# A change to a kernel

A Trainium2 kernel in raw Bass. Each change is traced through the code before it is run; then its result is given, and at the end why.

## The inputs

The reference program's inputs, by name, type and shape:

~~~text
L0_attn_hidden_states: float32 [8, 256, 256]
L0_attn_Wq: float32 [2048, 256]
L0_attn_Wk: float32 [2048, 256]
L0_attn_Wv: float32 [2048, 256]
L0_attn_Wg: float32 [2048, 256]
L0_attn_Wo: float32 [256, 2048]
L0_attn_Ws1: float32 [16, 256]
L0_attn_Ws2: float32 [1024, 16]
L0_attn_bs2: float32 [1024]
L0_attn_g_norm_weight: float32 [128]
L0_ffn_gate_W_packed: int32 [2048, 128]
L0_ffn_gate_scales: float32 [2048, 8]
L0_ffn_up_W_packed: int32 [2048, 128]
L0_ffn_up_scales: float32 [2048, 8]
L0_ffn_down_W_packed: int32 [256, 1024]
L0_ffn_down_scales: float32 [256, 64]
~~~

## The kernel

This version passes the check below. Parts that the changes do not touch are left out, as marked.

~~~python
from contextlib import ExitStack
import numpy as np
import concourse.bass as bass
from concourse import mybir
F32 = mybir.dt.float32
F32R = mybir.dt.float32r
F16 = mybir.dt.float16
I32 = mybir.dt.int32
ALU = mybir.AluOpType
ACT = mybir.ActivationFunctionType
AX_X = mybir.AxisListType.X
P = 128
B, T, D = 8, 256, 256
H, DK, DV, M = 16, 128, 128, 64
# ... lines 15 to 17 left out
BP = B // 2
TOK = 2 * T
KT = D // P
NT = TOK // P
# ... lines 22 to 26 left out
STEPS = HP * BP
# ... lines 28 to 32 left out
def build(nc, x, w_qkvg, w_packed, w_scaled, w_slot, w_slot1, g_norm, rope_tab, out):
    with ExitStack() as ctx:
# ... lines 35 to 38 left out
        acc = sb("acc", [P, BP * NT, D])
        xh = sb("xh", [P, KT, B * T], F32R)
        xl = sb("xl", [P, KT, B * T], F32R)
        wqk = [sb(f"wqk_{s}", [P, KT, 512], F32R) for s in ("hi", "lo")]
        wvg = [sb(f"wvg_{s}", [P, KT, 512], F32R) for s in ("hi", "lo")]
        wgu = [sb(f"wgu_{s}", [P, KT, 512], F32R) for s in ("hi", "lo")]
        wod = [sb(f"wod_{s}", [P, 4, D], F32R) for s in ("hi", "lo")]
        raw = sb("raw", [P, KT * 1024])
# ... lines 47 to 51 left out
        h1 = sb("h1", [SLOT_K, BP, TOK], F32R)
# ... lines 53 to 56 left out
        ident = sb("ident", [P, P])
        esT = [sb(f"esT{i}", [P, TOK]) for i in range(2)]
        enzT = [sb(f"enzT{i}", [P, TOK]) for i in range(2)]
        esJ = sb("esJ", [P, NT, P])
# ... lines 61 to 64 left out
        vS = [sb(f"vS{i}", [P, NT, 256]) for i in range(2)]
        G = [sb(f"G{i}", [P, NT * 256]) for i in range(2)]
# ... lines 67 to 72 left out
        og = sb("og", [P, NT * 256])
# ... lines 74 to 87 left out
        bns = sb("bns", [P, NT, 6])
        mv = sb("mv", [P, NT, 2])
        bank = [ctx.enter_context(nc.psum_tensor(f"bank{i}", [P, 512], F32)) for i in range(8)]
        pj = bank[0:4]
        sc = bank[4:6]
        rg = bank[6:8]
        x_in = [sem(f"x_in{i}") for i in range(BP)]
# ... lines 95 to 99 left out
        vg_full, qk_full, ffn_full = sem("vg_full"), sem("qk_full"), sem("ffn_full")
        xT_full, h1_full = sem("xT_full"), sem("h1_full")
        ws2_hi = sem("ws2_hi")
        scales_set, out_w, gn_half = sem("scales_set"), sem("out_w"), sem("gn_half")
        A_off, W_off, v_ready, gtanh, p_ready, osq_done = (
            sem("A_off"), sem("W_off"), sem("v_ready"), sem("gtanh"), sem("p_ready"), sem("osq_done"))
        ogT_hi, ff_sq, ff_tanh, inter_hi = sem("ogT_hi"), sem("ff_sq"), sem("ff_tanh"), sem("inter_hi")
        swapped, es_ready, J_ready, w_hi = sem("swapped"), sem("es_ready"), sem("J_ready"), sem("w_hi")
        xh_done, h1_done, ws1_hi = sem("xh_done"), sem("h1_done"), sem("ws1_hi")
        A_diag, W_diag, G_ready, okz_done, mx_done = (
            sem("A_diag"), sem("W_diag"), sem("G_ready"), sem("okz_done"), sem("mx_done"))
        ssum_done, rs_done, rs2_done, ms_done, msn_done, mse_done, scal_done = (
            sem("ssum_done"), sem("rs_done"), sem("rs2_done"), sem("ms_done"), sem("msn_done"),
            sem("mse_done"), sem("scal_done"))
        og_done, ogT_lo, acc_done, qe_ready = sem("og_done"), sem("ogT_lo"), sem("acc_done"), sem("qe_ready")
        ff_arg, ff_gelu, inter_done = sem("ff_arg"), sem("ff_gelu"), sem("inter_done")
        cos_done, sin_done, clip_done, scan_done, enz_ready = (
            sem("cos_done"), sem("sin_done"), sem("clip_done"), sem("scan_done"), sem("enz_ready"))
        code_step = sem("code_step")
        ws2_lo, h1_lo = sem("ws2_lo"), sem("h1_lo")
        bn_done, mv_done, var_done, xn_done, xl_done = (
            sem("bn_done"), sem("mv_done"), sem("var_done"), sem("xn_done"), sem("xl_done"))
        mlp_w, down_w = sem("mlp_w"), sem("down_w")
        roped, sub_done, inter_lo, pow_done, w_lo = (
            sem("roped"), sem("sub_done"), sem("inter_lo"), sem("pow_done"), sem("w_lo"))
        const_set, consts, ws1_lo, xpow_done = sem("const_set"), sem("consts"), sem("ws1_lo"), sem("xpow_done")
        x_rows = x.rearrange("b (n p) d -> p (b n) d", p=P)
        out_rows = out.rearrange("b (n p) d -> p (b n) d", p=P)
# ... lines 128 to 134 stand in the diff
        def wait(eng, s, value):
            if not isinstance(value, int) or value > 0:
                eng.wait_ge(s, value)
        def tokens(bp, tile=None):
            return slice(bp * TOK, (bp + 1) * TOK) if tile is None else slice(
                bp * TOK + tile * P, bp * TOK + (tile + 1) * P)
        def sc_bank(bp, kind, i=0):
            return sc[(SC_STEP * bp + SC_SLOTS[kind][i]) % 2]
        def each_stage(eng, stage):
            for bp in range(BP):
                stage(0, bp, bp == 0, False)
            with eng.Fori(1, HP - 1) as hp:
                for bp in range(BP):
                    stage(hp, bp, False, False)
            for bp in range(BP):
                stage(HP - 1, bp, False, bp == BP - 1)
        def three(pe, dst, stat, mov, start, stop):
            pe.matmul(dst, stat[0], mov[0], start=start, stop=False)
# ... lines 153 to 156 left out
        def _(sp):
            for bp in range(BP):
                sp.dma_start(acc[:, bp * NT:(bp + 1) * NT, :],
                             x_rows[:, bp * NT:(bp + 1) * NT, :]).then_inc(x_in[bp], 16)
# ... lines 161 to 176 left out
            for bp in range(BP):
                sp.wait_ge(acc_done, 2 * ((HP - 1) * BP + bp + 1))
                sp.dma_start(out_rows[:, bp * NT:(bp + 1) * NT, :],
                             acc[:, bp * NT:(bp + 1) * NT, :]).then_inc(out_sent, 16)
            sp.wait_ge(out_sent, 16 * BP)
        @block.tensor
        def _(pe):
            def project_vg(n, bp, hp, i, free):
# ... lines 185 to 188 left out
                for k in range(KT):
                    mm = three(pe, pj[i][:, :], [a[:, k, tokens(bp, i)] for a in xhl],
                               [w[:, k, :] for w in wvg], k == 0, k == KT - 1)
                mm.then_inc(vg_full, 1)
            def project_qk(n, bp, hp, i):
                if i == 0:
                    wait(pe, w_lo, 4 * hp + W_QK + 1)
                pe.wait_ge(G_ready, 4 * n + i + 1)
                for k in range(KT):
                    mm = three(pe, pj[i][:, :], [w[:, k, i * P:(i + 1) * P] for w in wqk],
                               [a[:, k, tokens(bp)] for a in xhl], k == 0, k == KT - 1)
                mm.then_inc(qk_full, 1)
            def mlp_up(st, bp, hp, i):
# ... lines 202 to 205 left out
                for k in range(KT):
                    mm = three(pe, pj[i][:, :], [w[:, k, col:col + P] for w in wgu],
                               [a[:, k, tokens(bp)] for a in xhl], k == 0, k == KT - 1)
                mm.then_inc(ffn_full, 1)
            def slot_scores(n, bp, hp):
                if bp == 0:
                    pe.wait_ge(ws2_lo, 4 * hp + 4)
                pe.matmul(sc_bank((bp - 1) % BP, "S")[:, :] if n is not None else sc[1][:, :],
                          ws2[:, :], h1[:, bp, :], start=True, stop=True).then_inc(S_full, 1)
            def slot_transpose(dst, src):
                for i in range(NT):
                    mm = pe.transpose(dst[:, i * P:(i + 1) * P], src[:, i * P:(i + 1) * P], ident[:, :])
                mm.then_inc(E_full, 1)
# ... lines 219 to 228 left out
            def slot_reads(st):
                pe.wait_ge(A_off, 4 * st + 4)
                pe.wait_ge(J_ready, 2 * st + 1)
                for b in range(2):
                    for h in range(2):
                        a = At[2 * h + b]
                        c = b * 256 + h * M
                        pe.matmul(rg[0][:, c:c + M], a[:, 0, :], esJ[:, 2 * b, h * M:(h + 1) * M],
                                  start=True, stop=True)
                        c += P
                        pe.matmul(rg[0][:, c:c + M], a[:, 1, :], esJ[:, 2 * b, h * M:(h + 1) * M],
                                  start=True, stop=False)
                        mm = pe.matmul(rg[0][:, c:c + M], a[:, 2, :], esJ[:, 2 * b + 1, h * M:(h + 1) * M],
                                       start=False, stop=True)
                mm.then_inc(ok_full, 1)
# ... lines 244 to 251 left out
            def values(st, bp, b):
                for h in range(2):
                    pe.wait_ge(W_off, 4 * st + 2 * h + b + 1)
                    w = Wt[2 * h + b]
                    v0 = vS[bp % 2][:, 2 * b, h * DV:(h + 1) * DV]
                    v1 = vS[bp % 2][:, 2 * b + 1, h * DV:(h + 1) * DV]
                    c = h * DV
                    pe.matmul(rg[b][:, c:c + DV], w[:, 0, :], v0, start=True, stop=True)
                    c += 256
                    pe.matmul(rg[b][:, c:c + DV], w[:, 1, :], v0, start=True, stop=False)
                    mm = pe.matmul(rg[b][:, c:c + DV], w[:, 2, :], v1, start=False, stop=True)
                mm.then_inc(o_full, 1)
            def gated_transpose(done):
                pe.wait_ge(og_done, 2 * done)
                for h in range(2):
                    for i in range(NT):
                        mm = pe.transpose(rg[h][:, i * P:(i + 1) * P],
                                          og[:, i * 256 + h * DV:i * 256 + (h + 1) * DV], ident[:, :])
                    mm.then_inc(ogT_full, 1)
            def outputs(done, b, hp, free_okz):
                if b == 0:
                    pe.wait_ge(ogT_hi, 2 * done)
                    pe.wait_ge(ogT_lo, 2 * done)
                    pe.wait_ge(inter_lo, 2 * done)
                    wait(pe, w_lo, 4 * hp + W_OD + 1)
                elif free_okz is not None:
                    pe.wait_ge(okz_done, free_okz)
                for tt in range(2):
                    cols = slice((2 * b + tt) * P, (2 * b + tt + 1) * P)
                    for s in range(4):
                        src = ogT if s < 2 else inter
                        mm = three(pe, rg[1 - b][:, tt * D:(tt + 1) * D],
                                   [src[u][s % 2][:, cols] for u in range(2)],
                                   [w[:, s, :] for w in wod], s == 0, s == 3)
                mm.then_inc(out_full, 1)
# ... lines 287 to 297 stand in the diff
                pe.wait_ge(xh_done, KT * (bp + 1))
                for k in range(KT):
                    mm = three(pe, dst[:, :], [w[:, k, :] for w in ws1_s],
                               [a[:, k, tokens(bp)] for a in xhl], k == 0, k == KT - 1)
                mm.then_inc(h1_full, 1)
            pe.wait_ge(consts, 1)
            transpose_x(0)
# ... lines 305 to 339 stand in the diff
                mlp_up(st, bp, hp, 0)
                mlp_up(st, bp, hp, 1)
# ... lines 342 to 347 stand in the diff
                    pe.wait_ge(A_off, 4 * st + 3)
                    slot_scores(st, nbp, nhp)
                if not first:
# ... lines 351 to 360 stand in the diff
                slot_reads(st)
                if not first:
                    outputs(st, 0, php, None)
                if not last:
                    project_vg(st + 1, nbp, nhp, 2, True)
                if not first:
                    outputs(st, 1, php, st + 1)
# ... lines 368 to 380 stand in the diff
                        pe.wait_ge(qe_ready, st + 1)
                        pe.wait_ge(A_off, 4 * st + 4)
                    elif i > 1:
                        pe.wait_ge(W_off, 4 * st + i - 1)
                    elif not last:
                        pe.wait_ge(clip_done, st + 2)
# ... lines 387 to 393 stand in the diff
                if not last:
                    pe.wait_ge(es_ready, st + 2)
                    slot_transpose(sc_bank(bp, "E", 0), esT[nbp % 2])
# ... lines 397 to 402 stand in the diff
            outputs(STEPS, 0, HP - 1, None)
            outputs(STEPS, 1, HP - 1, None)
        @block.scalar
        def _(act):
            def split_hi(hp, which):
                if which == W_VG:
                    wait(act, vg_full, 16 * hp)
                    act.wait_ge(raw_in, 16 * hp + 16)
                    dst, src = wvg[0][:, :, :], raw_k[:, :, 512:1024]
                elif which == W_QK:
                    wait(act, qk_full, 16 * hp)
                    act.wait_ge(raw_in, 16 * hp + 16)
                    dst, src = wqk[0][:, :, :], raw_k[:, :, 0:512]
                elif which == W_GU:
                    wait(act, ffn_full, 16 * hp)
                    act.wait_ge(mlp_w, 2 * hp + 2)
                    dst, src = wgu[0][:, :, :], mlp_raw
                else:
                    wait(act, out_full, 8 * hp)
                    act.wait_ge(out_w, hp + 1)
                    act.wait_ge(down_w, 2 * hp + 2)
                    dst, src = wod[0][:, :, :].rearrange("p s c -> p (s c)"), od_raw
                act.activation(dst, src, ACT.Copy).then_inc(w_hi, 1)
            def prepare_scales(hp):
# ... lines 427 to 432 stand in the diff
                wait(act, S_full, BP * hp)
                act.wait_ge(ws2_in, 16 * hp + 16)
                act.activation(ws2[:, :], ws2_raw[:, :], ACT.Copy).then_inc(ws2_hi, 1)
            def copy_v(n, par, i):
                act.wait_ge(vg_full, 4 * n + i + 1)
                if i == 0:
                    wait(act, o_full, 2 * (n - 1))
                act.activation(vS[par][:, i, :], pj[i][:, 0:256], ACT.Copy).then_inc(v_ready, 1)
                wait(act, G_ready, 4 * n + i - 1)
                act.activation(th[i % 2][:, :], pj[i][:, 256:512], ACT.Tanh, scale=0.5).then_inc(gtanh, 1)
            def swap_halves(n, i):
                act.wait_ge(qk_full, 4 * n + i + 1)
                wait(act, roped, 4 * n + i - 1)
                act.activation(xs[i % 2][0:64, :], pj[i][64:128, :], ACT.Copy)
                act.activation(xs[i % 2][64:128, :], pj[i][0:64, :], ACT.Copy).then_inc(swapped, 1)
            def slot_exp(n, par):
                act.wait_ge(clip_done, n + 1)
                act.activation(esT[par][:, :], esT[par][:, :], ACT.Exp).then_inc(es_ready, 1)
            def copy_J(n, which, src):
                act.wait_ge(E_full, 2 * n + which + 1)
                if which == 0:
                    wait(act, ok_full, n)
                    act.activation(esJ[:, :, :].rearrange("p n m -> p (n m)"), src, ACT.Copy).then_inc(J_ready, 1)
                else:
                    wait(act, okz_done, n)
                    act.activation(enzJ[:, :], src, ACT.Copy).then_inc(J_ready, 1)
# ... lines 459 to 462 left out
            def square_o(st, b):
                act.wait_ge(o_full, 2 * st + b + 1)
                wait(act, ms_done, 2 * st + b)
                act.activation(osq[:, :], rg[b][:, :], ACT.Square).then_inc(osq_done, 1)
            def gated_hi(done, h):
                act.wait_ge(ogT_full, 2 * (done - 1) + h + 1)
                wait(act, out_full, 2 * (done - 1))
                act.activation(ogT[0][h][:, :], rg[h][:, :], ACT.Copy).then_inc(ogT_hi, 1)
# ... lines 471 to 481 left out
                act.activation(inter[0][e][:, :], ffb[e][:, :], ACT.Copy).then_inc(inter_hi, 1)
            def x_hi(bp):
                for k in range(KT):
                    act.wait_ge(xT_full, KT * bp + k + 1)
                    act.activation(xh[:, k, tokens(bp)], rg[k][:, :], ACT.Copy).then_inc(xh_done, 1)
            def inner_copy(bp, src):
                act.wait_ge(h1_full, bp + 1)
                for g in range(2):
                    rows = slice(g * GROUP, g * GROUP + RANK)
                    act.activation(h1[rows, bp, :], src[rows, :], ACT.Copy).then_inc(h1_done, 1)
            act.wait_ge(ws1_in, 16)
            for k in range(KT):
                ins = act.activation(ws1_s[0][:, k, :], ws1[:, k, :], ACT.Copy)
            ins.then_inc(ws1_hi, 1)
            act.wait_ge(const_set, 4)
            split_hi(0, W_VG)
            x_hi(0)
# ... lines 499 to 522 stand in the diff
                a_args = (A_diag, A_off, At, bp, "A", st)
                w_args = (W_diag, W_off, Wt, bp, "W", st)
                more = not (isinstance(hp, int) and hp == HP - 1)
                off_diagonal(*a_args, 0, SCALE)
                off_diagonal(*a_args, 1, SCALE)
                gate_square(st, 0)
                gate_tanh(st, 0)
                if bp == 1:
                    split_hi(hp, W_OD)
                if bp == 3 and more:
# ... lines 533 to 538 stand in the diff
                    slot_exp(st + 1, npar)
# ... lines 540 to 551 stand in the diff
                    copy_v(st + 1, npar, 2)
                    copy_v(st + 1, npar, 3)
                hidden_hi(st, 0)
                hidden_hi(st, 1)
                if not last:
# ... lines 557 to 562 stand in the diff
                    if i == 1 and bp == 3 and more:
# ... lines 564 to 569 stand in the diff
                    copy_J(st + 1, 1, sc_bank(bp, "E", 1)[:, :])
                square_o(st, 1)
            each_stage(act, stage)
            gated_hi(STEPS, 0)
            gated_hi(STEPS, 1)
        @block.vector
        def _(dve):
            cos = rope[:, 0, :].unsqueeze(1).to_broadcast([P, 2, T])
            sin = rope[:, 1, :].unsqueeze(1).to_broadcast([P, 2, T])
            def two(ap):
                return ap.rearrange("p (b t) -> p b t", b=2)
            def diagonal(full, done, dst, bp, kind, st, i, mask, used):
                dve.wait_ge(full, 4 * st + i + 1)
                wait(dve, *used)
                src = sc_bank(bp, kind, i)[:, 0:3 * P].rearrange("p (n t) -> p n t", n=3)
                dve.tensor_tensor(dst[i][:, 0:3:2, :], src[:, 0:3:2, :], mask[:, :, :], ALU.mult).then_inc(done, 1)
            def sum_squares(st, b):
                dve.wait_ge(osq_done, 2 * st + b + 1)
# ... lines 588 to 604 left out
            def gate_o(par, b):
                for q in range(4):
                    c = slice((4 * b + q) * P, (4 * b + q + 1) * P)
                    ins = dve.scalar_tensor_tensor(
                        out=og[:, c], in0=rg[b][:, q * P:(q + 1) * P], scalar=scal[:, 4 * b + q:4 * b + q + 1],
                        in1=G[par][:, c], op0=ALU.mult, op1=ALU.mult)
                ins.then_inc(og_done, 1)
            def gated_lo(done, h):
                dve.wait_ge(ogT_hi, 2 * (done - 1) + h + 1)
                wait(dve, out_full, 2 * (done - 1))
                dve.tensor_tensor(ogT[1][h][:, :], rg[h][:, :], ogT[0][h][:, :].bitcast(F32),
                                  ALU.subtract).then_inc(ogT_lo, 1)
            def clip(n, par, src):
# ... lines 618 to 620 left out
                dve.tensor_scalar(esT[par][:, :], src, CLAMP, -CLAMP, ALU.min, ALU.max).then_inc(clip_done, 1)
            def gate_g(n, par, i):
                dve.wait_ge(gtanh, 4 * n + i + 1)
                if i == 0:
                    wait(dve, og_done, 2 * (n - 1))
                dve.scalar_tensor_tensor(out=G[par][:, i * 256:(i + 1) * 256], in0=th[i % 2][:, :], scalar=1.0,
                                         in1=pj[i][:, 256:512], op0=ALU.add, op1=ALU.mult).then_inc(G_ready, 1)
            def cumulate(n, par):
                dve.wait_ge(es_ready, n + 1)
                wait(dve, E_full, 2 * (n - 1))
                wait(dve, qe_ready, n - 1)
                for b in range(2):
                    c = slice(b * T, (b + 1) * T)
                    dve.tensor_tensor_scan(enzT[par][:, c], esT[par][:, c], esT[par][:, c], 0.0,
                                           ALU.add, ALU.max).then_inc(scan_done, 1)
            def invert(n, par, b):
                dve.wait_ge(scan_done, 2 * n + b + 1)
                c = slice(b * T, (b + 1) * T)
                dve.reciprocal(enzT[par][:, c], enzT[par][:, c]).then_inc(enz_ready, 1)
            def softmax_in(st):
                dve.wait_ge(ok_full, st + 1)
                dve.wait_ge(J_ready, 2 * st + 2)
                wait(dve, pT_full, st)
                wait(dve, ssum_done, st)
                dve.tensor_tensor(sm[:, :], rg[0][:, :], enzJ[:, :], ALU.mult).then_inc(okz_done, 1)
                dve.wait_ge(okz_done, st + 1)
# ... lines 647 to 660 left out
            def add_share(done, bp, b):
                dve.wait_ge(out_full, 2 * (done - 1) + b + 1)
                wait(dve, acc_done, 2 * (done - 1) + b)
                a = acc[:, bp * NT + 2 * b:bp * NT + 2 * b + 2, :].rearrange("p n c -> p (n c)")
                dve.tensor_tensor(a, rg[1 - b][:, :], a, ALU.add).then_inc(acc_done, 1)
# ... lines 666 to 678 left out
            def slot_query(st, par):
                dve.wait_ge(pT_full, st + 1)
                wait(dve, W_full, 4 * st)
                dve.tensor_tensor(qe[:, :], rg[1][:, :], enzT[par][:, :], ALU.mult).then_inc(qe_ready, 1)
# ... lines 683 to 688 left out
            def decode(hp, part):
                if part == 0:
                    dve.wait_ge(packed_in, 16 * hp + 16)
                    ins = dve.tensor_scalar(packed[:, :], packed[:, :], 0xFF, None, ALU.bitwise_and)
                else:
                    dve.wait_ge(code_step, 5 * hp + part)
                if part == 1:
                    ins = dve.scalar_tensor_tensor(out=codes[:, :], in0=packed[:, :], scalar=12, in1=packed[:, :],
                                                   op0=ALU.logical_shift_left, op1=ALU.bitwise_or)
                if part == 2:
                    ins = dve.tensor_scalar(packed[:, :], codes[:, :], 9, 0x0E000E00, ALU.logical_shift_left,
                                            ALU.bitwise_and)
                if part == 3:
                    ins = dve.tensor_scalar(codes[:, :], codes[:, :], 12, -0x7FFF8000, ALU.logical_shift_left,
                                            ALU.bitwise_and)
                if part == 4:
                    ins = dve.tensor_tensor(packed[:, :], packed[:, :], codes[:, :], ALU.bitwise_or)
                ins.then_inc(code_step, 1)
            def normalise(bp):
                dve.wait_ge(x_in[bp], 16)
                wait(dve, mv_done, NT * bp)
                wait(dve, xn_done, bp)
                for i in range(NT):
                    dve.bn_stats(bns[:, i, :], acc[:, bp * NT + i, :]).then_inc(bn_done, 1)
                for i in range(NT):
                    dve.wait_ge(bn_done, bp * NT + i + 1)
                    if i == 0 and bp:
                        dve.wait_ge(xpow_done, bp)
                    dve.bn_aggr(mv[:, i, :], bns[:, i, :]).then_inc(mv_done, 1)
# ... lines 718 to 727 stand in the diff
                for k in range(KT):
                    dve.wait_ge(xh_done, KT * bp + k + 1)
                    dve.tensor_tensor(xl[:, k, tokens(bp)], rg[k][:, :], xh[:, k, tokens(bp)].bitcast(F32),
                                      ALU.subtract).then_inc(xl_done, 1)
            def slot_lo(hp):
                rows = slice(GROUP, 2 * GROUP)
                dve.wait_ge(ws2_hi, hp + 1)
                dve.tensor_tensor(ws2[rows, :], ws2_raw[rows, :], ws2[rows, :].bitcast(F32),
                                   ALU.subtract).then_inc(ws2_lo, 4)
            def inner_lo(bp, src):
                dve.wait_ge(h1_done, 2 * bp + 2)
                dve.tensor_tensor(h1[2 * GROUP:2 * GROUP + RANK, bp, :], src[0:RANK, :],
                                  h1[0:RANK, bp, :].bitcast(F32), ALU.subtract).then_inc(h1_lo, 1)
            normalise(0)
            x_lo(0)
# ... lines 743 to 768 stand in the diff
                more = not (isinstance(hp, int) and hp == HP - 1)
                a_args = (A_full, A_diag, At, bp, "A", st)
                w_args = (W_full, W_diag, Wt, bp, "W", st)
                if bp == 3 and more:
                    slot_lo(hp + 1)
                diagonal(*a_args, 0, mask_a, (ok_full, st))
# ... lines 775 to 783 stand in the diff
                diagonal(*a_args, 2, mask_a, (ok_full, st))
                if not first:
                    gate_o(npar, 1)
# ... lines 787 to 792 stand in the diff
                if not first:
                    gated_lo(st, 0)
                gate_gelu(st, 1)
# ... lines 796 to 806 stand in the diff
                    add_share(st, pbp, 0)
                if bp == 2 and more:
                    decode(hp + 1, 2)
                if bp == 3 and more:
                    decode(hp + 1, 4)
                if not last:
                    invert(st + 1, npar, 1)
                    gate_g(st + 1, npar, 2)
                softmax_sum(st)
                softmax_inverse(st)
                if not first:
                    add_share(st, pbp, 1)
                if not last:
                    gate_g(st + 1, npar, 3)
                slot_query(st, par)
                if bp == 1 and more:
                    decode(hp + 1, 0)
                if not last:
# ... lines 825 to 834 stand in the diff
                if bp == 2 and more:
                    decode(hp + 1, 3)
            each_stage(dve, stage)
            sum_squares(STEPS - 1, 1)
            norm_arg(STEPS)
            gate_scale(STEPS)
            gate_o((BP - 1) % 2, 0)
            gate_o((BP - 1) % 2, 1)
            gated_lo(STEPS, 0)
            gated_lo(STEPS, 1)
            add_share(STEPS, BP - 1, 0)
            add_share(STEPS, BP - 1, 1)
        @block.gpsimd
        def _(pool):
            def split_lo(hp, which):
                pool.wait_ge(w_hi, 4 * hp + which + 1)
                if which == W_VG:
                    dst, src, hi = wvg[1][:, :, :], raw_k[:, :, 512:1024], wvg[0][:, :, :]
# ... lines 853 to 860 left out
            def dequantise(hp, which):
# ... lines 862 to 864 left out
                if which == W_GU:
                    pool.wait_ge(w_lo, 4 * hp + W_QK + 1)
                    for k in range(KT):
# ... lines 868 to 873 left out
            def rotate(n, i):
                pool.wait_ge(cos_done, 4 * n + i + 1)
                pool.wait_ge(sin_done, 4 * n + i + 1)
                wait(pool, A_full, 4 * n)
                pool.tensor_tensor(qkT[:, i, :], ra[i % 2][:, :], xs[i % 2][:, :], ALU.add).then_inc(roped, 1)
# ... lines 879 to 892 left out
            pool.memset(ident[:, :], 0.0)
            pool.memset(mask_a[:, :, :], SCALE).then_inc(const_set, 1)
            pool.memset(mask_w[:, :, :], 1.0).then_inc(const_set, 1)
            pool.memset(h1[0:2 * GROUP, :, :].bitcast(F32), 1.0).then_inc(const_set, 1)
            pool.wait_ge(const_set, 3)
            pool.memset(h1[2 * GROUP:, :, :].bitcast(F32), 0.0).then_inc(const_set, 1)
            pool.wait_ge(const_set, 4)
            pool.affine_select(out=ident[:, :], in_=ident[:, :], compare_op=ALU.not_equal, fill=1.0, base=0,
                               pattern=[[-1, P]], channel_multiplier=1)
            for m in (mask_a, mask_w):
                ins = pool.affine_select(out=m[:, :, :], in_=m[:, :, :], compare_op=ALU.is_ge, fill=0.0, base=0,
                                         pattern=[[0, 2], [1, P]], channel_multiplier=-1)
            ins.then_inc(consts, 1)
            def x_pow(bp):
                pool.wait_ge(var_done, bp + 1)
                if bp:
                    pool.wait_ge(xn_done, bp)
                pool.tensor_tensor(rstd[:, 0:NT], mse[:, 0:NT], mhalf[:, 0:NT], ALU.pow).then_inc(xpow_done, 1)
            x_pow(0)
            pool.wait_ge(ws1_hi, 1)
            pool.tensor_tensor(ws1_s[1], ws1, ws1_s[0].bitcast(F32), ALU.subtract).then_inc(ws1_lo, 1)
# ... lines 914 to 929 stand in the diff
                    split_lo(hp, W_OD)
                if bp == 3 and more:
# ... lines 932 to 937 stand in the diff
                hidden_lo(st, 1)
                if not last:
                    for i in range(4):
                        rotate(st + 1, i)
                        if i == 1 and bp == 3 and more:
                            split_lo(hp + 1, W_GU)
            each_stage(pool, stage)
            norm_pow(STEPS)
def lay_out(a):
    c = np.ascontiguousarray
    def heads(w):
        return w.reshape(HP, 2, P, P, KT).transpose(0, 3, 4, 1, 2)
    q, k, v, g = (heads(a[f"L0_attn_{n}"]) for n in ("Wq", "Wk", "Wv", "Wg"))
    qk = np.stack([q, k], axis=4).reshape(HP, P, KT, 512)
    vg = np.stack([v, g], axis=3).reshape(HP, P, KT, 512)
    qkvg = np.concatenate([qk, vg], axis=3).reshape(HP, P, KT * 1024)
    def units(w):
        return w.reshape(HP, P, 2, w.shape[1]).transpose(0, 3, 2, 1).reshape(HP, w.shape[1], 2 * P)
# ... lines 956 to 963 left out
    slot1 = np.zeros((P, KT, P), a["L0_attn_Ws1"].dtype)
    for g in range(0, SLOT_K, GROUP):
        slot[:, g:g + RANK] = a["L0_attn_Ws2"].reshape(HP, P, RANK).transpose(0, 2, 1)
        slot[:, g + RANK] = a["L0_attn_bs2"].reshape(HP, P)
        slot1[:, :, g:g + RANK] = a["L0_attn_Ws1"].reshape(RANK, P, KT).transpose(1, 2, 0)
# ... lines 969 to 988 left out
~~~

## The check

Each version is built for the chip and then run in the instruction-level simulator with its race detector on. The run must end, and the outputs must be finite and agree with the reference within bounds. A version can fail by a data race, a semaphore race, a deadlock, NaN or inf, wrong values, a read of memory that it has not written, or a refusal by the build. The simulator fills memory that was never written with NaN and refuses most reads of bytes that still belong to an earlier tile.

## Change 1, to the kernel above

~~~diff
--- before.py
+++ after.py
@@ -128,7 +128,8 @@
         raw_k = raw[:, :].rearrange("p (k n) -> p k n", k=KT)
         mlp_raw = raw[:, 0:1024].rearrange("p (k n) -> p k n", k=KT)
         od_raw = raw[:, 1024:2048]
-        xn = og[:, :].rearrange("p (n d) -> p n d", n=NT)
+        xn = [og[:, :].rearrange("p (n d) -> p n d", n=NT), G[1][:, :].rearrange("p (n d) -> p n d", n=NT),
+              vS[1][:, :, :], og[:, :].rearrange("p (n d) -> p n d", n=NT)]
         ws1 = osq[:, 0:KT * P].rearrange("p (k n) -> p k n", k=KT)
         ws1_s = [ogT[s][0][:, 0:KT * P].rearrange("p (k n) -> p k n", k=KT) for s in range(2)]
         xhl = (xh, xl)
@@ -287,11 +288,20 @@
             def transpose_x(bp):
                 pe.wait_ge(xn_done, bp + 1)
                 for k in range(KT):
-                    if bp:
-                        pe.wait_ge(xh_done, KT * (bp - 1) + k + 1)
-                        pe.wait_ge(xl_done, KT * (bp - 1) + k + 1)
+                    if bp == 1:
+                        pe.wait_ge(xh_done, k + 1)
+                        pe.wait_ge(xl_done, k + 1)
+                    if bp == 2 and k == 0:
+                        pe.wait_ge(h1_done, 4)
+                        pe.wait_ge(h1_lo, 2)
+                    if bp == 2 and k == 1:
+                        pe.wait_ge(J_ready, 2)
+                    if bp == 3 and k == 0:
+                        pe.wait_ge(okz_done, 1)
+                    if bp == 3 and k == 1:
+                        pe.wait_ge(qe_ready, 1)
                     for i in range(NT):
-                        mm = pe.transpose(rg[k][:, i * P:(i + 1) * P], xn[:, i, k::KT], ident[:, :])
+                        mm = pe.transpose(rg[k][:, i * P:(i + 1) * P], xn[bp][:, i, k::KT], ident[:, :])
                     mm.then_inc(xT_full, 1)
             def slot_inner(bp, dst):
                 pe.wait_ge(xl_done, KT * (bp + 1))
@@ -305,35 +315,27 @@
             pe.wait_ge(ws1_lo, 1)
             slot_inner(0, sc[0])
             for i in range(NT):
+                if i == 3:
+                    pe.wait_ge(h1_lo, 1)
+                    pe.wait_ge(h1_done, 2)
+                    slot_scores(None, 0, 0)
                 project_vg(0, 0, 0, i, False)
-            pe.wait_ge(h1_lo, 1)
-            pe.wait_ge(h1_done, 2)
-            slot_scores(None, 0, 0)
             transpose_x(1)
+            project_qk(0, 0, 0, 0)
+            project_qk(0, 0, 0, 1)
             pe.wait_ge(es_ready, 1)
             slot_transpose(sc[0], esT[0])
-            pe.wait_ge(enz_ready, 2)
-            slot_transpose(sc[1], enzT[0])
-            pe.wait_ge(J_ready, 1)
-            slot_inner(1, sc[0])
-            for i in range(4):
-                project_qk(0, 0, 0, i)
-            transpose_x(2)
-            pe.wait_ge(J_ready, 2)
-            slot_inner(2, sc[1])
-            transpose_x(3)
-            pe.wait_ge(h1_done, 4)
-            pe.wait_ge(h1_lo, 2)
-            slot_inner(3, sc[0])
+            project_qk(0, 0, 0, 2)
+            slot_inner(1, rg[0])
+            project_qk(0, 0, 0, 3)
             def stage(hp, bp, first, last):
                 st = 4 * hp + bp
                 nbp = (bp + 1) % BP
                 nhp = hp + 1 if bp == BP - 1 else hp
                 php = hp - 1 if bp == 0 else hp
                 for i in (0, 1):
-                    if first:
-                        pe.wait_ge(h1_done, 2 * (BP - i))
-                        pe.wait_ge(h1_lo, BP - i)
+                    if first and i == 1:
+                        pe.wait_ge(clip_done, 1)
                     else:
                         pe.wait_ge(J_ready, 2 * st + i + 1)
                     scores(st, bp, i, hp)
@@ -342,6 +344,9 @@
                 for i in (2, 3):
                     pe.wait_ge(A_off, 4 * st + i - 1)
                     scores(st, bp, i, hp)
+                if first:
+                    pe.wait_ge(enz_ready, 2)
+                    slot_transpose(rg[1], enzT[0])
                 mlp_up(st, bp, hp, 2)
                 mlp_up(st, bp, hp, 3)
                 if not last:
@@ -351,10 +356,12 @@
                     gated_transpose(st)
                 if not last:
                     project_vg(st + 1, nbp, nhp, 0, True)
+                if first:
+                    transpose_x(2)
+                if not last:
                     project_vg(st + 1, nbp, nhp, 1, True)
                 if first:
-                    pe.wait_ge(xl_done, KT * BP)
-                    pe.wait_ge(xh_done, KT * BP)
+                    slot_inner(2, rg[1])
                 else:
                     pe.wait_ge(ogT_hi, 2 * st - 1)
                     pe.wait_ge(ogT_lo, 2 * st - 1)
@@ -368,13 +375,19 @@
                 if not last:
                     project_vg(st + 1, nbp, nhp, 3, True)
                 pe.wait_ge(p_ready, st + 1)
-                wait(pe, acc_done, 2 * st - 1)
+                if first:
+                    pe.wait_ge(h1_done, 6)
+                    pe.wait_ge(h1_lo, 3)
+                else:
+                    pe.wait_ge(acc_done, 2 * st - 1)
                 for i in range(NT):
                     mm = pe.transpose(rg[1][:, i * P:(i + 1) * P], sm[:, i * P:(i + 1) * P], ident[:, :])
                 mm.then_inc(pT_full, 1)
                 if not last:
                     project_qk(st + 1, nbp, nhp, 0)
                 for i in range(4):
+                    if first and i == 2:
+                        transpose_x(3)
                     if not last and i != 1:
                         project_qk(st + 1, nbp, nhp, max(i, 1))
                     if i == 0:
@@ -387,7 +400,7 @@
                     slot_weights(st, bp, i)
                 pe.wait_ge(v_ready, 4 * st + 4)
                 if first:
-                    pe.wait_ge(okz_done, 1)
+                    slot_inner(3, rg[1])
                 else:
                     pe.wait_ge(acc_done, 2 * st)
                 values(st, bp, 0)
@@ -397,6 +410,9 @@
                     pe.wait_ge(W_off, 4 * st + 4)
                     pe.wait_ge(enz_ready, 2 * (st + 2))
                     slot_transpose(sc_bank(bp, "E", 1), enzT[nbp % 2])
+                if first:
+                    pe.wait_ge(h1_done, 8)
+                    pe.wait_ge(h1_lo, 4)
                 values(st, bp, 1)
             each_stage(pe, stage)
             gated_transpose(STEPS)
@@ -427,6 +443,7 @@
                 act.wait_ge(scaled_in, 16 * hp + 16)
                 act.activation(scaled[:, 0:512], scaled[:, 0:512], ACT.Copy, scale=2.0 ** 14)
                 act.activation(scaled[:, 512:768], scaled[:, 512:768], ACT.Copy, scale=2.0 ** 13).then_inc(scales_set, 1)
+            def prepare_out(hp):
                 act.wait_ge(w_lo, 4 * hp + W_QK + 1)
                 act.activation(od_raw[:, 0:512], scaled[:, 768:1280], ACT.Copy, scale=gn[:, 0:1]).then_inc(out_w, 1)
             def split_slot(hp):
@@ -499,24 +516,24 @@
             split_slot(0)
             inner_copy(0, sc[0])
             split_hi(0, W_QK)
-            for i in range(NT):
-                copy_v(0, 0, i)
+            prepare_scales(0)
+            copy_v(0, 0, 0)
+            copy_v(0, 0, 1)
+            copy_v(0, 0, 2)
             slot_exp(0, 0)
-            x_hi(1)
-            copy_J(0, 0, sc[0][:, :])
-            copy_J(0, 1, sc[1][:, :])
-            inner_copy(1, sc[0])
-            for i in range(4):
-                swap_halves(0, i)
-            x_hi(2)
-            inner_copy(2, sc[1])
-            x_hi(3)
-            inner_copy(3, sc[0])
+            copy_v(0, 0, 3)
             act.wait_ge(const_in, 32)
             act.activation(gn[:, :], gn[:, :], ACT.Copy, scale=0.5).then_inc(gn_half, 1)
             act.wait_ge(gn_half, 1)
-            prepare_scales(0)
+            prepare_out(0)
+            x_hi(1)
+            swap_halves(0, 0)
+            swap_halves(0, 1)
+            copy_J(0, 0, sc[0][:, :])
             split_hi(0, W_GU)
+            swap_halves(0, 2)
+            inner_copy(1, rg[0])
+            swap_halves(0, 3)
             def stage(hp, bp, first, last):
                 st = 4 * hp + bp
                 npar = (bp + 1) % 2
@@ -533,6 +550,8 @@
                     split_hi(hp + 1, W_VG)
                 off_diagonal(*a_args, 2, SCALE)
                 off_diagonal(*a_args, 3, SCALE)
+                if first:
+                    copy_J(0, 1, rg[1][:, :])
                 gate_square(st, 1)
                 gate_tanh(st, 1)
                 if not last:
@@ -540,12 +559,17 @@
                 if not first:
                     gated_hi(st, 0)
                     gated_hi(st, 1)
+                if first:
+                    x_hi(2)
                 if not last:
                     copy_v(st + 1, npar, 0)
                     copy_v(st + 1, npar, 1)
+                if first:
+                    inner_copy(2, rg[1])
                 if bp == 3 and more:
                     split_hi(hp + 1, W_QK)
                     prepare_scales(hp + 1)
+                    prepare_out(hp + 1)
                 act.wait_ge(sub_done, st + 1)
                 act.activation(sm[:, :], sm[:, :], ACT.Exp).then_inc(p_ready, 1)
                 if not last:
@@ -557,6 +581,8 @@
                     swap_halves(st + 1, 0)
                     swap_halves(st + 1, 1)
                 for i in range(4):
+                    if first and i == 2:
+                        x_hi(3)
                     if not last and i > 1:
                         swap_halves(st + 1, i)
                     off_diagonal(*w_args, i, 1.0)
@@ -564,6 +590,8 @@
                         split_hi(hp + 1, W_GU)
                     if i == 1 and bp == 2 and more:
                         split_slot(hp + 1)
+                if first:
+                    inner_copy(3, rg[1])
                 square_o(st, 0)
                 if not last:
                     copy_J(st + 1, 0, sc_bank(bp, "E", 0)[:, :])
@@ -718,10 +746,8 @@
                 dve.wait_ge(mv_done, (bp + 1) * NT)
                 dve.tensor_scalar(mse[:, 0:NT], mv[:, :, 1], EPS, None, ALU.add).then_inc(var_done, 1)
                 dve.wait_ge(xpow_done, bp + 1)
-                if bp:
-                    dve.wait_ge(xT_full, KT * bp)
                 for i in range(NT):
-                    ins = dve.tensor_scalar(xn[:, i, :], acc[:, bp * NT + i, :], mv[:, i, 0:1],
+                    ins = dve.tensor_scalar(xn[bp][:, i, :], acc[:, bp * NT + i, :], mv[:, i, 0:1],
                                             rstd[:, i:i + 1], ALU.subtract, ALU.mult)
                 ins.then_inc(xn_done, 1)
             def x_lo(bp):
@@ -743,26 +769,24 @@
             normalise(1)
             slot_lo(0)
             inner_lo(0, sc[0])
-            for i in range(NT):
-                gate_g(0, 0, i)
+            gate_g(0, 0, 0)
+            decode(0, 0)
+            gate_g(0, 0, 1)
+            decode(0, 1)
+            gate_g(0, 0, 2)
             clip(0, 0, sc[1][:, :])
+            decode(0, 2)
+            gate_g(0, 0, 3)
+            decode(0, 3)
+            decode(0, 4)
             x_lo(1)
             cumulate(0, 0)
-            invert(0, 0, 0)
-            invert(0, 0, 1)
-            inner_lo(1, sc[0])
             dve.wait_ge(const_in, 32)
             for i in range(4):
                 rope_cos(0, i)
                 rope_sin(0, i)
-            normalise(2)
-            x_lo(2)
-            inner_lo(2, sc[1])
-            normalise(3)
-            for part in range(5):
-                decode(0, part)
-            x_lo(3)
-            inner_lo(3, sc[0])
+                if i == 2:
+                    inner_lo(1, rg[0])
             def stage(hp, bp, first, last):
                 st = 4 * hp + bp
                 par, npar, pbp = bp % 2, (bp + 1) % 2, (bp - 1) % BP
@@ -775,9 +799,13 @@
                 if not first:
                     sum_squares(st - 1, 1)
                 diagonal(*a_args, 1, mask_a, (ok_full, st))
-                if not first:
+                if first:
+                    invert(0, 0, 0)
+                else:
                     norm_arg(st)
                 gate_arg(st, 0)
+                if first:
+                    invert(0, 0, 1)
                 if not first:
                     gate_scale(st)
                     gate_o(npar, 0)
@@ -787,6 +815,8 @@
                 gate_gelu(st, 0)
                 diagonal(*a_args, 3, mask_a, (ok_full, st))
                 hidden(st, 0)
+                if first:
+                    normalise(2)
                 gate_arg(st, 1)
                 if not last:
                     clip(st + 1, npar, sc_bank(bp, "S")[:, :])
@@ -796,11 +826,17 @@
                 if not first:
                     gated_lo(st, 1)
                 hidden(st, 1)
+                if first:
+                    x_lo(2)
                 if not last:
                     gate_g(st + 1, npar, 0)
                     cumulate(st + 1, npar)
                     gate_g(st + 1, npar, 1)
+                if first:
+                    inner_lo(2, rg[1])
                 softmax_in(st)
+                if first:
+                    normalise(3)
                 if not last:
                     invert(st + 1, npar, 0)
                 if not first:
@@ -825,10 +861,14 @@
                     rope_cos(st + 1, 0)
                     rope_sin(st + 1, 0)
                 for i in range(4):
+                    if first and i == 2:
+                        x_lo(3)
                     diagonal(*w_args, i, mask_w, (o_full, 2 * st))
                     if not last and i:
                         rope_cos(st + 1, i)
                         rope_sin(st + 1, i)
+                if first:
+                    inner_lo(3, rg[1])
                 sum_squares(st, 0)
                 if bp == 1 and more:
                     decode(hp + 1, 1)
@@ -914,16 +954,18 @@
             split_lo(0, W_VG)
             x_pow(1)
             split_lo(0, W_QK)
-            for i in range(4):
-                rotate(0, i)
-            x_pow(2)
-            x_pow(3)
             dequantise(0, W_GU)
+            rotate(0, 0)
+            rotate(0, 1)
             split_lo(0, W_GU)
+            rotate(0, 2)
+            rotate(0, 3)
             def stage(hp, bp, first, last):
                 st = 4 * hp + bp
                 more = not (isinstance(hp, int) and hp == HP - 1)
-                if not first:
+                if first:
+                    x_pow(2)
+                else:
                     norm_pow(st)
                 if bp == 1:
                     dequantise(hp, W_OD)
@@ -932,6 +974,8 @@
                     split_lo(hp + 1, W_VG)
                     split_lo(hp + 1, W_QK)
                 subtract_max(st)
+                if first:
+                    x_pow(3)
                 if bp == 3 and more:
                     dequantise(hp + 1, W_GU)
                 hidden_lo(st, 0)
~~~

### Trace

1. The hunks in order.
 - `xn` becomes four views: og, G[1], vS[1], og.
 - PE `transpose_x` gets per-bp waits before writing rg[0] and rg[1].
 - PE prologue: S scores move before project_vg 3, `slot_inner(1)` goes to rg[0], and bp 2 and 3 leave the prologue.
 - PE stage, first trip: sc waits, enz transpose into rg[1], transpose_x(2), slot_inner(2, rg[1]), transpose_x(3), slot_inner(3, rg[1]), and h1 waits.
 - ACT: `prepare_out` is split off, the prologue is reordered, and copy_J, x_hi and inner_copy move into stage 0.
 - DVE: the `xT_full` wait goes, decode moves earlier, and invert, normalise, x_lo and inner_lo move into stage 0.
 - Pool: dequantise comes before rotate, and x_pow(2) and x_pow(3) move into stage 0.

2. The xn views. og, G and vS all come from `sb` with the default dtype and 1024 elements per partition; `[P, NT, 256]` matches D=256. Slice `xn[bp][:, i, k::KT]` gives 128 columns, legal as before.
 - G[1]: normalise(1) writes it and transpose_x(1) reads it. The next writer, gate_g(1,1,0), waits gtanh 5, hence vg_full 5, which PE issues after transpose_x(1). Matmuls complete in program order (the Trainium skill's TensorE page).
 - og at bp 3: the earlier reader is transpose_x(0). DVE passed x_lo(0), hence xh_done 2, hence xT_full 2. The next writer is gate_o in stage 1, behind x_lo(3).

3. Does ACT overwrite vS[1] before transpose_x(2) reads it? PE issues project_vg(1,0), giving vg_full 5, before transpose_x(2), so the vg_full wait in copy_v(1,1,0) does not protect it. On ACT, however, `x_hi(2)` precedes that copy and waits xT_full 5 and 6, after both transposes. The overwrite is ordered by `act.wait_ge(xT_full, KT * bp + k + 1)`.

4. Statistics scratch. normalise(2) waits mv_done 8, xn_done 2 and its own xpow_done; x_pow(2) waits var_done 3 and xn_done 2 before rewriting rstd. normalise(3) repeats this with 12, 3 and xn_done 3. norm_arg and norm_pow start at stage 1, after x_lo(3), which implies xn_done 4 through PE and ACT.

5. Prologue PE against ACT and DVE. PE runs project_vg 0..2, S scores, project_vg 3, transpose_x(1), qk 0, qk 1, E transpose, qk 2, slot_inner(1), qk 3.
 - S scores wait h1_lo 1, h1_done 2 and ws2_lo 4; DVE posts these before gate_g. Clip follows gate_g(2), and slot_exp follows copy_v(2).
 - DVE decode parts 0..4 need packed_in and their own code_step, so code_step 5 is reached before x_lo(1).
 - Pool dequantise needs w_lo and, by name, scales and codes; its waits are left out. prepare_scales(0) now precedes it on ACT and decode needs no Pool result, so neither waits on dequantise.
 - prepare_out still waits w_lo before overwriting od_raw, and gn_half 1 precedes it.

6. Is there a cycle between rotate and split W_GU? Pool does dequantise, rotate 0, rotate 1, split_lo(W_GU), rotate 2, rotate 3. split_lo waits w_hi 3; ACT reaches split_hi(W_GU) after swaps 0 and 1 and copy_J(0,0), which need qk_full 2 and E_full 1. Neither needs rotate 2. swap 2 needs roped 1 and swap 3 roped 2, both from rotates ahead of the split. DVE inner_lo(1) at i=2 needs h1_done 4; ACT gives it after swap 2, and PE posts h1_full 2 right after qk 2. No cycle.

7. Prologue banks. sc[0] holds slot_inner(0); the E transpose overwrites it after the h1_done 2 and h1_lo 1 waits. slot_inner(1) overwrites rg[0] after xl_done 4 and xh_done 4. In stage 0 the A scores wait J_ready 1 for i=0 and clip_done 1 for i=1. SC_SLOTS is left out, but the removed waits (8 for i=0, guarding sc[0]; 6 for i=1, guarding sc[1]) show that mapping. The two new waits cover E in sc[0] and S in sc[1].

8. Does slot_scores(0, 1, ...) read h1[:, 1, :] too early? Its printed waits are A_off 3 and none on h1; transpose_x(2), with h1_done 4 and h1_lo 2, comes later. Earlier in stage 0 PE passes `pe.wait_ge(enz_ready, 2)`. DVE issues those reciprocals after inner_lo(1) in its queue, and inner_lo(1) itself waited h1_done 4. The skill's VectorE page warns that adjacent DVE instructions without a wait can expose stale tails. Here PE waits for an increment on a reciprocal, a compute instruction behind `inner_lo(1)` in that queue, and such an increment covers the earlier DVE compute too. The ACT half is ordered by inner_lo's own wait. The read is ordered indirectly.
 For bp 2 and bp 3, PE waits 6/3 and 8/4 in stage 0, before stages 1 and 2 read.

9. rg[1] through stage 0:
 - enz transpose, after xl_done 4;
 - transpose_x(2) k=1, after J_ready 2, posted by copy_J(0,1,rg[1]);
 - slot_inner(2), after xh_done 6 and xl_done 6;
 - P transpose, after h1_done 6 and h1_lo 3;
 - transpose_x(3) k=1, after qe_ready 1;
 - slot_inner(3), after xl_done 8;
 - values 1, after h1_done 8 and h1_lo 4.
 Each waits for the previous readers. ACT and DVE reads of one bank are chained: x_lo waits xh_done and inner_lo waits h1_done.

10. rg[0] through stage 0: slot_inner(1); transpose_x(2) k=0 after 4/2; slot_reads after slot_inner(2)'s xl_done 6; transpose_x(3) k=0 after okz_done 1, when softmax_in has read it; values 0 after xl_done 8. The removed okz_done wait before values is subsumed.

11. Deadlock in stage 0, first half. DVE runs diagonals 0 and 1, inverts, diagonals 2 and 3, hidden 0, normalise(2). Pool sits at x_pow(2), but all rotates and splits are finished, and nothing before normalise(2) on DVE needs later Pool work in the printed lines. ACT copy_J(0,1) needs E_full 2; PE gives it after A scores 3 and enz_ready 2, and DVE issued both inverts before diagonal 2. gate_tanh(1) then gets ff_arg from DVE after normalise(2). x_hi(2) needs PE's transpose_x(2), x_lo(2) follows, and slot_inner(2) follows project_vg(1,1). inner_copy(2) follows copy_v(1). All run forward.

12. Second half. normalise(3) needs x_pow(3), behind subtract_max, whose maximum comes from softmax_in ahead of normalise(3). At i=2 PE runs transpose_x(3) after slot_weights 0 and 1; ACT reaches x_hi(3) after W off-diagonals 0 and 1, and DVE reaches x_lo(3) after W diagonals 0 and 1. PE then needs W_off 1, already posted. inner_copy(3) and inner_lo(3) precede the sums that need values 0, and PE issues slot_inner(3) first. No cycle.

13. Lifetimes and later trips. ws1_s lives in ogT[0][0] and ogT[1][0]; slot_inner(3) reads it in stage 0. The first overwrite is gated_hi(1,0), behind ogT_full 1 in stage 1. xh/xl for bp 2 and 3 are waited in slot_inner(2) and slot_inner(3), before stages 1 and 2 project them. J_ready and E_full stand at 2 before the new pair for st+1, so later counts 2*st+i+1 stay true. A middle hp trip takes the unchanged branches; `prepare_scales` then `prepare_out` equals the old body. The last trip has no new work.

14. Ranking. No certain or possible fault was found. The riskiest new access is slot_scores reading h1 for bp 1, closed by `pe.wait_ge(enz_ready, 2)` through DVE order. Next is vS[1], closed by x_hi(2). Left-out waits in dequantise and mlp_up remain a small risk. The forecast is a pass.

Verdict before the run: it passes the check (chance of passing: 83 in 100).

### Result

The version passed the check.

## Why change 1 passed

A near version failed with a data race:

~~~text
RaceCondition: Single-core race (core 0)
WRITE(vS1) without proper synchronization with prior op READ(vS1) which is PE instruction #125, but this WRITE is only synchronized with PE instructions through #124.
Prior Instruction I-273 :  PE Matmult wait:S[h1_lo]>=2 out=[dt.float32@bank6_set:[[512, 128], [1, 128]]] in=[dt.float32@ident_set:[[128, 128], [1, 128]], dt.float32@vS1_set:[[1024, 128], [2, 128]]] start_tensor_calc=True stop_tensor_calc=True is_transpose=True tile_size=(128, 128) tile_position=(0, 0) 
[cut]
~~~

From that version to this one:

~~~diff
--- before.py
+++ after.py
@@ -560,9 +560,8 @@
                     gated_hi(st, 0)
                     gated_hi(st, 1)
+                if first:
+                    x_hi(2)
                 if not last:
                     copy_v(st + 1, npar, 0)
-                if first:
-                    x_hi(2)
-                if not last:
                     copy_v(st + 1, npar, 1)
                 if first:
~~~

The tightest place is `vS[1]`, which `xn[2]` reuses. `transpose_x(2)` reads it on PE, and ACT's `copy_v(1, 1, 0)` then overwrites it.

That copy's own `act.wait_ge(vg_full, 4 * n + i + 1)` asks for `vg_full` 5. `project_vg` posts 5 before PE reaches `transpose_x(2)`, so it orders nothing against the transposes. What keeps the order is `x_hi(2)` ahead of the copy: `act.wait_ge(xT_full, KT * bp + k + 1)` asks for 5 and 6, posted by the last transposes of k=0 and k=1. By then all eight reads are complete.

In the near version the first copy precedes `x_hi(2)`. Its message names the read: PE instruction #125, I-273, an is_transpose Matmult on vS1 with step 2, into bank6, which is `rg[0]`, behind `h1_lo` >= 2. That is `transpose_x(2)` at k=0. The write is synchronized only through #124, likely the last matmul of `project_vg(1, 1, 0, 0, True)`. The printed part of the message does not name the writer, but the only ACT write to `vS[1]` ahead of `x_hi(2)` in the near version is `copy_v(1, 1, 0)`.

The deciding rule comes from the code and the message: a wait orders only the PE work up to the increment it asks for.

The trace in hindsight. Step 3 decided it: it showed that `vg_full` 5 is too early and that `x_hi(2)` closes the gap. The near version's message confirms the first half, and the pass with `x_hi(2)` moved ahead of the copy bears out the second.

Step 5 is false in one clause: "DVE posts these before gate_g". DVE posts `h1_lo` and `ws2_lo`; `h1_done` is posted by ACT in `inner_copy`. The conclusion stands, since ACT runs `inner_copy(0, sc[0])` before the prologue's `copy_v` calls.

Step 5 on `dequantise`, step 6 on `w_hi` 3 and step 12 on the maximum rest partly on left-out lines. The pass settles these doubts, and the `slot_scores` doubt of step 8, for the simulator only; no chip run is shown.

To carry over. When a buffer with a later owner is borrowed as scratch, check that the later owner's first write waits, directly or through its engine's earlier waits, on an increment posted after the last scratch read; a wait on an earlier increment from the same reader engine is not enough.
